# A change to a kernel

A Trainium2 kernel in raw Bass. Each change is traced through the code before it is run; then its result is given, and at the end why.

## The inputs

From the reference program:

~~~python
kernel_name = 'mk_adaln_attn_ffn_d1_seqx_r4_7d7228'
~~~

The reference program's inputs, by name, type and shape:

~~~text
x: float32 [4, 512, 256]
cond_512: float32 [4, 128]
L0_cond_down_project: float32 [256, 64]
L0_cond_down_gamma: float32 [128, 64]
L0_cond_down_beta: float32 [128, 64]
L0_cond_up_project: float32 [64, 256]
L0_cond_up_gamma: float32 [128, 256]
L0_cond_up_beta: float32 [128, 256]
L0_attn_Wp: float32 [256, 40]
L0_attn_bp: float32 [40]
L0_attn_Wv: float32 [256, 256]
L0_attn_Wo: float32 [256, 256]
L0_cond2_W_dec: float32 [128, 7710]
L0_cond2_b_dec: float32 [7710]
L0_cond2_V: float32 [30, 256]
L0_ffn_gate_w: float32 [8, 256]
L0_ffn_expert_w: float32 [8, 256, 256]
~~~

## The kernel

This version passes the check below.

~~~python
from contextlib import ExitStack
import concourse.bass as bass
from concourse import mybir
F32 = mybir.dt.float32
ALU = mybir.AluOpType
ACT = mybir.ActivationFunctionType
AX_X = mybir.AxisListType.X
P = 128
B, T, D = 4, 512, 256
TT = T // P
DC = D // P
HD = 64
H, DEPTH = 8, 5
DH = D // H
NF = 2 ** DEPTH
HG = 4
NG = H // HG
K = 30
KP = 32
E = 8
CW = 2 * P
U_COLS = D * K // 4
U_PIECE = U_COLS // 4
ROWS = 2 * CW
WARM = 8
PAIRS = [(g, 0, ((0, 0, 256), (1, 128, 128)), True, True, True) for g in range(NG)]
for _g in range(NG):
    PAIRS += [(_g, 1, ((0, 256, 256), (1, 256, 256)), False, True, False),
              (_g, 1, ((2, 256, 256), (3, 384, 128)), True, False, True)]
BP = len(PAIRS)
ALL = B * BP
BC = 2 * NG
def pair(p):
    return p // BP, PAIRS[p % BP]
def chunk(p):
    return sum(pair(i)[1][5] for i in range(p))
def width(p):
    return sum(n for _, _, n in pair(p)[1][2])
def masks(p):
    return sum(pair(i)[1][3] for i in range(p + 1))
def opening(p):
    return pair(p)[1][1] == 1 and pair(p)[1][4]
def adds(p):
    return sum(opening(i) for i in range(p + 1))
ALL_T, FIRST, SECOND = (0, 1, 2, 3), (0, 1), (2, 3)
def part(b, ts):
    return 1 if ts == FIRST else b + 2
def scaler(s):
    return "scalar" if s[2] == 0 and s[3] != SECOND else "vector"
def features(b, ts):
    return [("bias", b, ts), ("tanh", b, ts), ("feat", b, ts)]
PROLOGUE = [("gdn", (0,)), ("gup", 0), ("down", 0), ("gdn", (1, 2, 3)), ("up", 0, 0), ("up", 0, 1), ("gup", 1),
            ("VL", 0, 0), ("VL", 0, 1), *features(0, FIRST), ("VL", 0, 2), ("VL", 0, 3), ("bias", 0, SECOND),
            ("phi", 0, 0, FIRST), ("phi", 0, 1, FIRST), ("tanh", 0, SECOND), ("scores", 0), ("feat", 0, SECOND),
            ("down", 1)]
EARLY_BANK = {("gdn", (0,)): 0, ("gup", 0): 1, ("down", 0): 2, ("gdn", (1, 2, 3)): 3, ("up", 0, 0): 4, ("up", 0, 1): 5,
              ("gup", 1): 0, ("VL", 0, 0): 1, ("VL", 0, 1): 2, ("VL", 0, 2): 4, ("VL", 0, 3): 5,
              ("phi", 0, 0, FIRST): 1, ("phi", 0, 1, FIRST): 2}
def after_scores(b):
    n1, prv = b + 1, b - 1
    gaps = [[] for _ in range(BP)]
    if n1 < B:
        gaps[0] += [("up", n1, 0), ("up", n1, 1)]
        gaps[4] += [("phi", n1, 0, ALL_T), ("phi", n1, 1, ALL_T)]
    if b == 0:
        gaps[0] = [("phi", b, 0, SECOND), ("phi", b, 1, SECOND)] + gaps[0]
        gaps[1] += [("U", 1)]
        gaps[2] += [("VL", n1, 2), ("VL", n1, 3)]
        gaps[3] += [("U", 3)]
        gaps[5] += [("gup", 3), ("Uadd",)]
    elif n1 < B:
        gaps[0] += [("WoU",)] if b == 1 else []
        gaps[1] += [("zs", prv, ALL_T), ("zo", prv, 0), ("zo", prv, 1), ("VL", n1, 0), ("VL", n1, 1)]
        gaps[2] += [("VL", n1, 2), ("VL", n1, 3)]
    else:
        gaps[1] += [("zs", prv, ALL_T), ("zo", prv, 0), ("zo", prv, 1)]
        gaps[4] += [("zs", b, FIRST), ("zo", b, 0)]
    if prv >= 0:
        gaps[3] += [("zoT", prv, 0), ("zoT", prv, 1)]
    return gaps
def after_context(b):
    n1, n2, prv = b + 1, b + 2, b - 1
    gaps = [[] for _ in range(BP)]
    if b == 0:
        gaps[0] += [("U", 0)]
        gaps[1] += [("VL", n1, 0), ("VL", n1, 1)]
        gaps[2] += features(n1, ALL_T) + [("U", 2)]
        gaps[3] += [("Q",), ("gup", n2)]
        gaps[4] += [("G", 0), ("ubT",)]
        gaps[5] += [("G", 1), ("down", n2)]
    else:
        gaps[0] += [("zT", prv, ALL_T)]
        gaps[3] += [("out", prv, 0)]
        gaps[4] += [("out", prv, 1)]
        gaps[5] += [("out", prv, 2)]
    if b >= 1 and n1 < B:
        gaps[2] += features(n1, ALL_T)
    if prv >= 1:
        gaps[1] += [("out", prv - 1, 3)]
    if b >= 1 and n2 < B:
        gaps[5] += [("down", n2)]
    if b == B - 1:
        gaps[2] += [("zT", b, FIRST)]
        gaps[5] = [("zoT", b, 0), ("out", prv, 2), ("out", prv, 3)]
    return gaps
ORDER = list(PROLOGUE)
for _b in range(B):
    for _i, (_a, _c) in enumerate(zip(after_scores(_b), after_context(_b))):
        _p = _b * BP + _i
        if _p + 1 < ALL:
            ORDER += [("scores", _p + 1)]
        ORDER += _a + [("context", _p)]
        ORDER += _c
        if _p + 1 < ALL and opening(_p + 1):
            ORDER += [("add", _p + 1)]
ORDER += [("zT", B - 1, SECOND), ("out", B - 1, 0), ("zs", B - 1, SECOND), ("zo", B - 1, 1),
          ("out", B - 1, 1), ("zoT", B - 1, 1), ("out", B - 1, 2), ("out", B - 1, 3)]
NO_BANK = ("scores", "context", "add", "bias", "tanh", "feat", "Uadd", "zo")
EARLY = 6
WORK, _turns, _late = {}, [0] * EARLY, 0
for _n, _s in enumerate(s for s in ORDER if s[0] not in NO_BANK):
    if _s in EARLY_BANK:
        _k = EARLY_BANK[_s]
    else:
        _k, _late = 1 - _late % 2, _late + 1
    WORK[_s] = (_n, _k, _turns[_k])
    _turns[_k] += 1
EARLY_TURNS = [sum(k == i for k in EARLY_BANK.values()) for i in range(EARLY)]
def build(nc, x_tr, first, lift, vl, mix, bp, W_dec, b_dec, expert_tr, out_tr):
    with ExitStack() as ctx:
        def sb(name, shape, dt=F32):
            return ctx.enter_context(nc.sbuf_tensor(name, shape, dt))
        def ps(name, shape, dt=F32):
            return ctx.enter_context(nc.psum_tensor(name, shape, dt))
        def sem(name):
            return ctx.enter_context(nc.semaphore(name))
        first_sb = sb("first_sb", [P, KP + 2 * HD + DC * HD])
        cond_c = first_sb[:, 0:KP]
        gam_dn = first_sb[:, KP:KP + 2 * HD]
        dproj = first_sb[:, KP + 2 * HD:].rearrange("p (c h) -> p c h", c=DC)
        lift_sb = sb("lift_sb", [P, 3 * D])
        gam_up = lift_sb[:, 0:2 * D]
        uproj = lift_sb[:, 2 * D:3 * D]
        w_vl = sb("w_vl", [P, DC, D + H * DEPTH])
        mix_sb = sb("mix_sb", [P, 2 * DC * D + D + DC * P + DC * E])
        wo = mix_sb[:, 0:DC * D].rearrange("p (c n) -> p c n", c=DC)
        wo_t = mix_sb[:, DC * D:2 * DC * D].rearrange("p (c n) -> p c n", c=DC)
        v4 = mix_sb[:, 2 * DC * D:2 * DC * D + D]
        wt = mix_sb[:, 2 * DC * D + D:]
        bp_b = sb("bp_b", [P, H * DEPTH])
        wdec = sb("wdec", [P, (D + 1) * K])
        bdec = sb("bdec", [P, DC, K])
        bdec_row = sb("bdec_row", [B, K])
        ex_t = sb("ex_t", [P, E, DC, D])
        ident = sb("ident", [P, P])
        level = sb("level", [P, HG, NF])
        level_d = sb("level_d", [P, HG * NF])
        rootc = sb("rootc", [P, 1])
        ones = sb("ones", [P, DH])
        rank8 = sb("rank8", [P, TT, E])
        cond_b = sb("cond_b", [P, B, P])
        w_dn = sb("w_dn", [P, B, DC, HD])
        w_up = sb("w_up", [P, B, D])
        u_row = sb("u_row", [P, U_COLS + K])
        u_raw = sb("u_raw", [P, DC, B, K])
        u_w = sb("u_w", [P, DC, B, KP])
        ub_row = sb("ub_row", [B, TT, KP])
        ub_col = sb("ub_col", [P, B])
        wo_u = sb("wo_u", [P, DC, B * KP])
        q_bd = sb("q_bd", [P, TT, E])
        tiles = sb("tiles", [P, 2, HG, CW])
        gexp = sb("gexp", [P, 2, D])
        x_t = sb("x_t", [P, B, DC, T])
        act_t = sb("act_t", [P, T // 2])
        h_t = sb("h_t", [P, DC, T])
        v_sb = sb("v_sb", [P, 2, TT, D + H * DEPTH])
        logit = sb("logit", [P, TT, H * DEPTH])
        sign = sb("sign", [P, TT * H, DEPTH])
        feat = sb("feat", [P, TT * H, NF])
        phi_t = sb("phi_t", [P, 2, NG, T])
        prob = sb("prob", [P, 2, HG, ROWS])
        rden = sb("rden", [P, CW])
        ctx_t = sb("ctx_t", [P, 2, NG, T])
        z_t = sb("z_t", [P, P])
        z_nat = sb("z_nat", [P, TT, KP])
        smax = sb("smax", [P, TT])
        kmax = sb("kmax", [P, TT])
        hit = sb("hit", [P, TT, E])
        key = sb("key", [P, TT, E])
        pick = sb("pick", [P, TT, E])
        zo = sb("zo", [P, TT, E, KP])
        zo_t = sb("zo_t", [P, 2, T])
        u_dram = nc.dram_tensor("u_scratch", (B, D * K), F32, kind="Internal").ap()
        s_ps = ps("s_ps", [P, HG, ROWS])
        c_ps = [ps(f"c_ps{i}", [P, 2 * CW]) for i in range(2)]
        work = [ps(f"work{i}", [P, T]) for i in range(2)]
        work += [s_ps[:, h, :] for h in range(HG)]
        ld_first, ld_lift, ld_vl, ld_bp, ld_mix, ld_wdec, ld_bdec, ld_ex = [
            sem("ld_" + n) for n in ("first", "lift", "vl", "bp", "mix", "wdec", "bdec", "ex")]
        ld_x = [sem(f"ld_x{b}") for b in range(B)]
        ident_ready = sem("ident_ready")
        consts = sem("consts")
        wide_ready = sem("wide_ready")
        rootc_ready = sem("rootc_ready")
        filled = sem("filled")
        emptied = [sem(f"emptied{i}") for i in range(EARLY)]
        logit_ready = sem("logit_ready")
        sign_ready = sem("sign_ready")
        feat_ready = sem("feat_ready")
        scored = sem("scored")
        exped = sem("exped")
        masked = sem("masked")
        summed = sem("summed")
        added = sem("added")
        ctx_ready = sem("ctx_ready")
        u_stored = sem("u_stored")
        u_moved = sem("u_moved")
        u_ready = sem("u_ready")
        zo_ready = sem("zo_ready")
        chain_v = sem("chain_v")
        chain_p = sem("chain_p")
        stored = sem("stored")
        def full(eng, step):
            eng.wait_ge(filled, WORK[step][0] + 1)
        def done(eng, step):
            eng.wait_ge(emptied[WORK[step][1]], WORK[step][2] + 1)
        def bank(step):
            return work[WORK[step][1]]
        def empty(step):
            return emptied[WORK[step][1]]
        block = ctx.enter_context(nc.Block())
        @block.sync
        def _(sp):
            sp.dma_start(first_sb[:], first).then_inc(ld_first, 16)
            sp.dma_start(x_t[:, 0], x_tr[0].rearrange("(c p) t -> p c t", p=P)).then_inc(ld_x[0], 16)
            sp.dma_start(w_vl[:], vl.rearrange("p (c n) -> p c n", c=DC)).then_inc(ld_vl, 16)
            sp.dma_start(x_t[:, 1], x_tr[1].rearrange("(c p) t -> p c t", p=P)).then_inc(ld_x[1], 16)
            sp.dma_start(wdec[:], W_dec).then_inc(ld_wdec, 16)
            sp.dma_start(mix_sb[:], mix).then_inc(ld_mix, 16)
            sp.dma_start(ex_t[:], expert_tr.rearrange("e (c p) f -> p e c f", p=P)).then_inc(ld_ex, 16)
            for b in range(2, B):
                sp.dma_start(x_t[:, b], x_tr[b].rearrange("(c p) t -> p c t", p=P)).then_inc(ld_x[b], 16)
            for s in ORDER:
                if s == ("U", 3):
                    done(sp, s)
                    for j in range(4):
                        sp.dma_start(u_dram[:, U_COLS * j:U_COLS * (j + 1)], u_row[KP * j:KP * j + B, 0:U_COLS]
                                     ).then_inc(u_stored, 16)
                    sp.wait_ge(u_stored, 16 * 4)
                    for c in range(DC):
                        sp.dma_start(u_raw[:, c], u_dram[:, P * K * c:P * K * (c + 1)].rearrange(
                            "b (p k) -> p b k", k=K)).then_inc(u_moved, 16)
                elif s[0] == "out":
                    _, b, i = s
                    c, half = i % DC, slice(CW * (i // DC), CW * (i // DC + 1))
                    done(sp, s)
                    sp.dma_start(out_tr[b, P * c:P * (c + 1), half], x_t[:, b, c, half]).then_inc(stored, 16)
            sp.wait_ge(stored, 16 * TT * B)
        @block.gpsimd
        def _(pool):
            nc.gpsimd.memset(ident[:], 0.0).then_inc(chain_p, 1)
            pool.wait_ge(chain_p, 1)
            nc.gpsimd.affine_select(out=ident[:], in_=ident[:], compare_op=ALU.not_equal, fill=1.0, base=0,
                                    pattern=[[-1, P]], channel_multiplier=1).then_inc(ident_ready, 1)
            for m in range(DEPTH + 1):
                lo, hi = (0, 1) if m == 0 else (2 ** (m - 1), 2 ** m)
                c = (2.0 ** (1 - max(m, 1)) - 2.0 ** -DEPTH) / DEPTH
                nc.gpsimd.memset(level[:, :, lo:hi], c ** 0.5)
            for e in range(E):
                nc.gpsimd.memset(rank8[:, :, e:e + 1], float(E - e))
            nc.gpsimd.memset(feat[:, :, 0:1], 1.0)
            nc.gpsimd.memset(ones[:], 1.0)
            nc.gpsimd.memset(q_bd[:], 0.0)
            nc.gpsimd.memset(u_w[:], 0.0)
            nc.gpsimd.memset(ub_row[:], 0.0).then_inc(consts, 1)
            pool.dma_start(bp_b[:], bp.rearrange("(a n) -> a n", a=1).broadcast_to([P, H * DEPTH])
                           ).then_inc(ld_bp, 16)
            pool.dma_start(bdec[:], b_dec[0:D * K].rearrange("(c p k) -> p c k", p=P, k=K)).then_inc(ld_bdec, 16)
            pool.dma_start(bdec_row[:], b_dec[D * K:].rearrange("(a k) -> a k", a=1).broadcast_to([B, K])
                           ).then_inc(ld_bdec, 16)
            for s in ORDER:
                if s[0] == "scores" and pair(s[1])[1][3]:
                    p = s[1]
                    pool.wait_ge(exped, p + 1)
                    tri = prob[:, p % 2].rearrange("p h (s q) -> p h s q", s=2)[:, :, :, 0:P]
                    nc.gpsimd.affine_select(out=tri, in_=tri, compare_op=ALU.is_ge, fill=0.0, base=0,
                                            pattern=[[0, HG], [0, 2], [1, P]], channel_multiplier=-1
                                            ).then_inc(masked, 1)
                elif s[0] == "zo" and s[1] < B - 1:
                    _, b, hf = s
                    done(pool, ("zs", b, ALL_T))
                    for t in (2 * hf, 2 * hf + 1):
                        ins = nc.gpsimd.tensor_tensor(zo[:, t], z_nat[:, t:t + 1, :].broadcast_to([P, E, KP]),
                                                      pick[:, t, :].unsqueeze(2).broadcast_to([P, E, KP]), ALU.mult)
                    ins.then_inc(zo_ready, 1)
        @block.scalar
        def _(act):
            act.dma_start(lift_sb[:], lift).then_inc(ld_lift, 16)
            for s in ORDER:
                if s[0] == "scores":
                    p = s[1]
                    act.wait_ge(scored, p + 1)
                    if p >= 2:
                        act.wait_ge(summed, p - 1)
                        if opening(p - 2):
                            act.wait_ge(added, adds(p - 2))
                    nc.scalar.activation(prob[:, p % 2, :, 0:width(p)], s_ps[:, :, 0:width(p)], ACT.Exp
                                         ).then_inc(exped, 1)
                elif s[0] == "down":
                    full(act, s)
                    nc.scalar.activation(act_t[:], bank(s)[:, 0:T // 2], ACT.Relu).then_inc(empty(s), 1)
                elif s[0] == "VL":
                    _, b, t = s
                    full(act, s)
                    nc.scalar.copy(v_sb[:, b % 2, t, :], bank(s)[:, 0:D + H * DEPTH]).then_inc(empty(s), 1)
                elif s[0] == "tanh":
                    _, b, ts = s
                    act.wait_ge(logit_ready, part(b, ts))
                    if b >= 1:
                        act.wait_ge(feat_ready, part(b, ts) - 1)
                    nc.scalar.activation(sign[:, H * ts[0]:H * (ts[-1] + 1)],
                                         logit[:, ts[0]:ts[-1] + 1].rearrange("p t (h l) -> p (t h) l", l=DEPTH),
                                         ACT.Tanh, scale=0.5).then_inc(sign_ready, 1)
                elif s[0] == "phi" and scaler(s) == "scalar":
                    _, b, g, ts = s
                    tok = slice(P * ts[0], P * (ts[-1] + 1))
                    if b == 0:
                        act.wait_ge(rootc_ready, 1)
                    full(act, s)
                    nc.scalar.activation(phi_t[:, b % 2, g, tok], bank(s)[:, tok], ACT.Copy, scale=rootc[:]
                                         ).then_inc(empty(s), 1)
                elif s[0] == "zT":
                    _, b, ts = s
                    rows = slice(KP * ts[0], KP * (ts[-1] + 1))
                    if b == 0:
                        done(act, ("ubT",))
                    full(act, s)
                    nc.scalar.activation(z_t[rows, :], bank(s)[rows, 0:P], ACT.Identity, bias=ub_col[rows, b:b + 1]
                                         ).then_inc(empty(s), 1)
                elif s[0] == "zoT":
                    full(act, s)
                    nc.scalar.copy(zo_t[:, :, CW * s[2]:CW * (s[2] + 1)], bank(s)[:].rearrange("p (e t) -> p e t", e=2)
                                   ).then_inc(empty(s), 1)
        @block.vector
        def _(dve):
            links = [0]
            def link(ins):
                links[0] += 1
                ins.then_inc(chain_v, 1)
                dve.wait_ge(chain_v, links[0])
            def normalise(m):
                b, g, half = m // BC, m % NG, m % BC // NG
                if m >= 1:
                    dve.wait_ge(ctx_ready, m)
                link(nc.vector.reciprocal(rden[:], c_ps[m % 2][:, CW:2 * CW]))
                nc.vector.tensor_tensor(ctx_t[:, b % 2, g, CW * half:CW * (half + 1)], c_ps[m % 2][:, 0:CW], rden[:],
                                        ALU.mult).then_inc(ctx_ready, 1)
            dve.wait_ge(ld_first, 16)
            nc.vector.tensor_copy(cond_b[:], cond_c[:, 0:B].unsqueeze(2).broadcast_to([P, B, P])).then_inc(wide_ready, 1)
            dve.wait_ge(consts, 1)
            dve.wait_ge(ident_ready, 1)
            link(nc.vector.tensor_tensor(level_d[:], level[:].rearrange("p h f -> p (h f)"), ident[:], ALU.mult))
            nc.vector.reduce_sum(rootc[:], level_d[:], AX_X).then_inc(rootc_ready, 1)
            for s in ORDER:
                kind = s[0]
                if kind == "gdn":
                    g = bank(s)[:].rearrange("p (b n) -> p b n", b=B)
                    full(dve, s)
                    bs, n = slice(s[1][0], s[1][-1] + 1), len(s[1])
                    link(nc.vector.tensor_tensor(w_dn[:, bs], dproj[:].unsqueeze(1).broadcast_to([P, n, DC, HD]),
                                                 g[:, bs, 0:HD].unsqueeze(2).broadcast_to([P, n, DC, HD]), ALU.mult))
                    nc.vector.tensor_tensor(w_dn[:, bs], w_dn[:, bs],
                                            g[:, bs, HD:2 * HD].unsqueeze(2).broadcast_to([P, n, DC, HD]), ALU.add
                                            ).then_inc(empty(s), 1)
                elif kind == "gup":
                    b = s[1]
                    dve.wait_ge(ld_lift, 16)
                    full(dve, s)
                    link(nc.vector.tensor_tensor(w_up[:, b, :], uproj[:], bank(s)[:, 0:D], ALU.mult))
                    nc.vector.tensor_tensor(w_up[:, b, :], w_up[:, b, :], bank(s)[:, D:2 * D], ALU.add
                                            ).then_inc(empty(s), 1)
                elif kind == "up":
                    _, b, j = s
                    full(dve, s)
                    half = slice(T // 2 * j, T // 2 * (j + 1))
                    nc.vector.tensor_tensor(h_t[:, :, half], bank(s)[:].rearrange("p (c t) -> p c t", c=DC),
                                            x_t[:, b, :, half], ALU.add).then_inc(empty(s), 1)
                elif kind == "bias":
                    _, b, ts = s
                    span = slice(ts[0], ts[-1] + 1)
                    if ts == FIRST:
                        dve.wait_ge(ld_bp, 16)
                    if b >= 1:
                        dve.wait_ge(sign_ready, part(b, ts) - 1)
                    done(dve, ("VL", b, ts[-1]))
                    nc.vector.tensor_tensor(logit[:, span], v_sb[:, b % 2, span, D:],
                                            bp_b[:].unsqueeze(1).broadcast_to([P, len(ts), H * DEPTH]), ALU.add
                                            ).then_inc(logit_ready, 1)
                elif kind == "phi" and scaler(s) == "vector":
                    _, b, g, ts = s
                    tok = slice(P * ts[0], P * (ts[-1] + 1))
                    full(dve, s)
                    nc.vector.tensor_scalar(phi_t[:, b % 2, g, tok], bank(s)[:, tok], rootc[:], None, op0=ALU.mult
                                            ).then_inc(empty(s), 1)
                elif kind == "Q":
                    full(dve, s)
                    for j in range(TT):
                        ins = nc.vector.tensor_copy(q_bd[KP * j:KP * j + KP, j, :], bank(s)[KP * j:KP * j + KP, 0:E])
                    ins.then_inc(empty(s), 1)
                elif kind == "U":
                    m = s[1]
                    if m == 3:
                        dve.wait_ge(ld_bdec, 32)
                        full(dve, s)
                        nc.vector.tensor_tensor(ub_row[:, :, 0:K],
                                                bank(s)[0:B, U_PIECE:U_PIECE + K].unsqueeze(1).broadcast_to([B, TT, K]),
                                                bdec_row[:].unsqueeze(1).broadcast_to([B, TT, K]), ALU.add)
                    full(dve, s)
                    nc.vector.tensor_copy(u_row[:, U_PIECE * m:U_PIECE * (m + 1)], bank(s)[:, 0:U_PIECE]
                                          ).then_inc(empty(s), 1)
                elif kind == "ubT":
                    full(dve, s)
                    nc.vector.tensor_copy(ub_col[:], bank(s)[:, 0:B]).then_inc(empty(s), 1)
                elif kind == "Uadd":
                    dve.wait_ge(u_moved, 16 * DC)
                    for c in range(DC):
                        ins = nc.vector.tensor_tensor(u_w[:, c, :, 0:K], u_raw[:, c],
                                                      bdec[:, c:c + 1, :].broadcast_to([P, B, K]), ALU.add)
                    ins.then_inc(u_ready, 1)
                elif kind == "WoU":
                    full(dve, s)
                    nc.vector.tensor_copy(wo_u[:].rearrange("p c n -> p (c n)"), bank(s)[:, 0:DC * P]
                                          ).then_inc(empty(s), 1)
                elif kind == "G":
                    full(dve, s)
                    nc.vector.tensor_tensor(gexp[:, s[1], :], bank(s)[:, 0:D], v4[:], ALU.add
                                            ).then_inc(empty(s), 1)
                elif kind == "context":
                    p = s[1]
                    if pair(p)[1][5]:
                        dve.wait_ge(summed, p + 1)
                        normalise(chunk(p))
                elif kind == "add":
                    p = s[1]
                    both = prob[:, p % 2].rearrange("p h (s q) -> p h s q", s=2)
                    dve.wait_ge(exped, p + 1)
                    nc.vector.tensor_tensor(tiles[:, chunk(p) % 2], both[:, :, 0, :], both[:, :, 1, :], ALU.add
                                            ).then_inc(added, 1)
                elif kind == "zs":
                    _, b, ts = s
                    nt = len(ts)
                    span = slice(ts[0], ts[-1] + 1)
                    sc = bank(s)[:, P:P + nt * E].rearrange("p (t e) -> p t e", e=E)
                    full(dve, s)
                    if b >= 1:
                        dve.wait_ge(zo_ready, 2 * b)
                    nc.vector.tensor_copy(z_nat[:, span, :].rearrange("p t k -> p (t k)"), bank(s)[:, 0:KP * nt])
                    link(nc.vector.reduce_max(smax[:, span], sc, AX_X))
                    link(nc.vector.tensor_tensor(hit[:, span], sc,
                                                 smax[:, span].unsqueeze(2).broadcast_to([P, nt, E]), ALU.is_ge))
                    link(nc.vector.tensor_tensor(key[:, span], hit[:, span], rank8[:, span], ALU.mult))
                    link(nc.vector.reduce_max(kmax[:, span], key[:, span], AX_X))
                    nc.vector.tensor_tensor(pick[:, span], key[:, span],
                                            kmax[:, span].unsqueeze(2).broadcast_to([P, nt, E]),
                                            ALU.is_equal).then_inc(empty(s), 1)
                elif kind == "zo" and s[1] == B - 1:
                    _, b, hf = s
                    done(dve, ("zs", b, SECOND if hf else FIRST))
                    for t in (2 * hf, 2 * hf + 1):
                        ins = nc.vector.tensor_tensor(zo[:, t], z_nat[:, t:t + 1, :].broadcast_to([P, E, KP]),
                                                      pick[:, t, :].unsqueeze(2).broadcast_to([P, E, KP]), ALU.mult)
                    ins.then_inc(zo_ready, 1)
                elif kind == "out":
                    _, b, i = s
                    full(dve, s)
                    c, half = i % DC, slice(CW * (i // DC), CW * (i // DC + 1))
                    nc.vector.tensor_tensor(x_t[:, b, c, half], bank(s)[:, 0:CW], x_t[:, b, c, half], ALU.add
                                            ).then_inc(empty(s), 1)
                elif kind == "feat":
                    _, b, ts = s
                    rows = slice(H * ts[0], H * (ts[-1] + 1))
                    dve.wait_ge(sign_ready, part(b, ts))
                    if b >= 1:
                        full(dve, ("phi", b - 1, NG - 1, SECOND if b == 1 else ALL_T))
                    link(nc.vector.tensor_copy(feat[:, rows, 1:2], sign[:, rows, 0:1]))
                    for i in range(1, DEPTH):
                        n = 2 ** i
                        ins = nc.vector.tensor_tensor(feat[:, rows, n:2 * n], feat[:, rows, 0:n],
                                                      sign[:, rows, i:i + 1].broadcast_to([P, H * len(ts), n]),
                                                      ALU.mult)
                        if i < DEPTH - 1:
                            link(ins)
                    ins.then_inc(feat_ready, 1)
        @block.tensor
        def _(pe):
            def mm(o, w, r, start=True, stop=True):
                return nc.tensor.matmul(o, w, r, start=start, stop=stop, skip_group_check=True)
            def tiled(o, w, r, start, stop):
                for j in range(P // DH):
                    part = slice(DH * j, DH * (j + 1))
                    ins = mm(o[part], w[:, part], r, start=start, stop=stop)
                return ins
            def scores(p):
                b, (g, _, units, _, first, _) = pair(p)
                if p == 0:
                    for k in range(2, EARLY):
                        pe.wait_ge(emptied[k], EARLY_TURNS[k])
                else:
                    pe.wait_ge(exped, p)
                if p % BP < NG:
                    done(pe, ("phi", b, g, ALL_T if b else FIRST))
                elif b == 0 and first:
                    done(pe, ("phi", b, g, SECOND))
                for i, (kt, q0, n) in enumerate(units):
                    for h in range(HG):
                        rows = slice(NF * h, NF * (h + 1))
                        ins = mm(s_ps[:, h, CW * i:CW * i + n], phi_t[rows, b % 2, g, P * kt:P * (kt + 1)],
                                 phi_t[rows, b % 2, g, q0:q0 + n])
                ins.then_inc(scored, 1)
            def context(p):
                b, (g, half, units, diagonal, first, last) = pair(p)
                m = chunk(p)
                pe.wait_ge(exped, p + 1)
                if diagonal:
                    pe.wait_ge(masked, masks(p))
                if first and m >= 2:
                    pe.wait_ge(ctx_ready, m - 1)
                if p % BP == 0:
                    done(pe, ("VL", b, TT - 1))
                if half and last:
                    pe.wait_ge(added, adds(p))
                    for h in range(HG):
                        mm(c_ps[m % 2][DH * h:DH * (h + 1), CW:2 * CW], ones[:], tiles[:, m % 2, h, :],
                           start=False, stop=False)
                for i, (kt, q0, n) in enumerate(units):
                    lo = q0 % CW
                    for h in range(HG):
                        ins = mm(c_ps[m % 2][DH * h:DH * (h + 1), lo:lo + n],
                                 v_sb[:, b % 2, kt, DH * (HG * g + h):DH * (HG * g + h + 1)],
                                 prob[:, p % 2, h, CW * i:CW * i + n], start=(kt == 0), stop=(last and i == 1))
                    if half and first:
                        continue
                    for h in range(HG):
                        ins = mm(c_ps[m % 2][DH * h:DH * (h + 1), CW + lo:CW + lo + n], ones[:],
                                 prob[:, p % 2, h, CW * i:CW * i + n], start=False, stop=(last and i == 1))
                ins.then_inc(summed, 1)
            pe.wait_ge(ident_ready, 1)
            for _ in range(WARM):
                mm(c_ps[0][:, 0:P], ident[:], ident[:])
            for s in ORDER:
                kind = s[0]
                if kind == "scores":
                    scores(s[1])
                    continue
                if kind == "context":
                    if s[1] == 0:
                        pe.wait_ge(consts, 1)
                    context(s[1])
                    continue
                if kind in NO_BANK:
                    continue
                _, k, turn = WORK[s]
                o = bank(s)
                if turn:
                    pe.wait_ge(emptied[k], turn)
                if kind == "gdn":
                    pe.wait_ge(wide_ready, 1)
                    for b in s[1]:
                        ins = mm(o[:, P * b:P * (b + 1)], cond_b[:, b, :], gam_dn[:])
                elif kind == "gup":
                    if s[1] == 0:
                        pe.wait_ge(ld_lift, 16)
                    ins = mm(o[:], cond_b[:, s[1], :], gam_up[:])
                elif kind == "down":
                    b = s[1]
                    if b <= 1:
                        done(pe, ("gdn", (0,) if b == 0 else (1, 2, 3)))
                    pe.wait_ge(ld_x[b], 16)
                    for c in range(DC):
                        for j in range(4):
                            ins = mm(o[DH * j:DH * (j + 1), 0:T // 2], w_dn[:, b, c, DH * (j % 2):DH * (j % 2 + 1)],
                                     x_t[:, b, c, T // 2 * (j // 2):T // 2 * (j // 2 + 1)],
                                     start=(c == 0), stop=(c == DC - 1))
                elif kind == "up":
                    _, b, j = s
                    if j == 0:
                        done(pe, ("gup", b))
                        done(pe, ("down", b))
                    for c in range(DC):
                        ins = mm(o[:, T // 2 * c:T // 2 * (c + 1)], w_up[HD * j:HD * (j + 1), b, P * c:P * (c + 1)],
                                 act_t[HD * j:HD * (j + 1), :])
                elif kind == "VL":
                    _, b, t = s
                    if t == 0:
                        if b == 0:
                            pe.wait_ge(ld_vl, 16)
                        done(pe, ("up", b, 0))
                        done(pe, ("up", b, 1))
                    for c in range(DC):
                        ins = tiled(o[:, 0:D + H * DEPTH], h_t[:, c, P * t:P * (t + 1)], w_vl[:, c, :],
                                    start=(c == 0), stop=(c == DC - 1))
                elif kind == "phi":
                    _, b, g, ts = s
                    pe.wait_ge(feat_ready, part(b, ts))
                    for t in ts:
                        ins = nc.tensor.transpose(
                            o[:, P * t:P * (t + 1)],
                            feat[:, H * t + HG * g:H * t + HG * (g + 1), :].rearrange("p h f -> p (h f)"), ident[:])
                elif kind == "Q":
                    pe.wait_ge(ld_mix, 16)
                    for c in range(DC):
                        ins = mm(o[:, 0:E], wt[:, P * c:P * (c + 1)], wt[:, DC * P + E * c:DC * P + E * (c + 1)],
                                 start=(c == 0), stop=(c == DC - 1))
                elif kind == "U":
                    m = s[1]
                    if m == 0:
                        pe.wait_ge(ld_wdec, 16)
                    for j in range(4):
                        lo = U_COLS * j + U_PIECE * m
                        ins = mm(o[KP * j:KP * (j + 1), 0:U_PIECE], cond_c[:], wdec[:, lo:lo + U_PIECE])
                    if m == 3:
                        ins = mm(o[0:KP, U_PIECE:U_PIECE + K], cond_c[:], wdec[:, D * K:(D + 1) * K])
                elif kind == "ubT":
                    done(pe, ("U", 3))
                    ins = nc.tensor.transpose(o[:, 0:B], ub_row[:].rearrange("b j k -> b (j k)"), ident[0:B, 0:B])
                elif kind == "WoU":
                    pe.wait_ge(u_ready, 1)
                    pe.wait_ge(ld_mix, 16)
                    for c in range(DC):
                        for d in range(DC):
                            ins = tiled(o[:, P * c:P * (c + 1)], wo_t[:, d, P * c:P * (c + 1)],
                                        u_w[:, d].rearrange("p b k -> p (b k)"), start=(d == 0), stop=(d == DC - 1))
                elif kind == "G":
                    pe.wait_ge(ld_mix, 16)
                    pe.wait_ge(ld_ex, 16)
                    for hc in range(DC):
                        for j in range(4):
                            ins = mm(o[KP * j:KP * (j + 1), 0:D], wt[:, P * hc:P * hc + KP],
                                     ex_t[:, 4 * s[1] + j, hc, :], start=(hc == 0), stop=(hc == DC - 1))
                elif kind == "zT":
                    _, b, ts = s
                    if b == 0:
                        done(pe, ("ubT",))
                        done(pe, ("WoU",))
                    pe.wait_ge(ctx_ready, BC * b + (NG if ts == FIRST else BC))
                    for c in range(2 * DC):
                        for t in ts:
                            tok = slice(P * t, P * (t + 1))
                            w = u_w[:, c, b, :] if c < DC else wo_u[:, c - DC, KP * b:KP * (b + 1)]
                            r = x_t[:, b, c, tok] if c < DC else ctx_t[:, b % 2, c - DC, tok]
                            ins = mm(o[KP * t:KP * (t + 1), 0:P], w, r, start=(c == 0), stop=(c == 2 * DC - 1))
                elif kind == "zs":
                    _, b, ts = s
                    done(pe, ("zT", b, ts))
                    if b == 0:
                        done(pe, ("Q",))
                    rows = slice(KP * ts[0], KP * (ts[-1] + 1))
                    nc.tensor.transpose(o[:, 0:KP * len(ts)], z_t[rows, :], ident[rows, rows])
                    ins = mm(o[:, P:P + len(ts) * E], z_t[rows, :],
                             q_bd[rows, ts[0]:ts[-1] + 1].rearrange("p t e -> p (t e)"))
                elif kind == "zoT":
                    _, b, hf = s
                    pe.wait_ge(zo_ready, 2 * b + hf + 1)
                    for e in range(2):
                        for i in range(2):
                            ins = nc.tensor.transpose(
                                o[:, CW * e + P * i:CW * e + P * (i + 1)],
                                zo[:, 2 * hf + i, 4 * e:4 * e + 4, :].rearrange("p e k -> p (e k)"), ident[:])
                elif kind == "out":
                    _, b, i = s
                    if b == 0 and i == 0:
                        done(pe, ("G", 0))
                        done(pe, ("G", 1))
                    row, half = slice(P * (i % DC), P * (i % DC + 1)), slice(CW * (i // DC), CW * (i // DC + 1))
                    for c in range(2 * DC):
                        if c == DC:
                            done(pe, ("zoT", b, i // DC))
                        w = wo[:, c, row] if c < DC else gexp[:, c - DC, row]
                        r = ctx_t[:, b % 2, c, half] if c < DC else zo_t[:, c - DC, half]
                        ins = tiled(o[:, 0:CW], w, r, start=(c == 0), stop=(c == 2 * DC - 1))
                ins.then_inc(filled, 1)
def kernel(**inputs):
    import numpy as np
    import concourse.bacc as bacc
    from concourse.bass_utils import run_bass_kernel_spmd as run
    def halves(a):
        return np.concatenate([a[P * c:P * (c + 1)] for c in range(DC)], axis=1)
    def padded(a, rows):
        return np.concatenate([a, np.zeros((rows - a.shape[0], a.shape[1]), a.dtype)], axis=0)
    a = {n.removeprefix("L0_"): np.asarray(v) for n, v in inputs.items()}
    v4 = np.concatenate([padded(a["cond2_V"], KP)] * 4, axis=0)
    given = {
        "x_tr": a["x"].transpose(0, 2, 1),
        "first": np.concatenate([padded(a["cond_512"], KP).T, a["cond_down_gamma"], a["cond_down_beta"],
                                 halves(a["cond_down_project"])], axis=1),
        "lift": np.concatenate([a["cond_up_gamma"], a["cond_up_beta"],
                                np.concatenate([a["cond_up_project"]] * 2, axis=0)], axis=1),
        "vl": halves(np.concatenate([a["attn_Wv"], a["attn_Wp"]], axis=1)),
        "mix": np.concatenate([halves(a["attn_Wo"]), halves(a["attn_Wo"].T), v4, halves(v4.T),
                               halves(a["ffn_gate_w"].T)], axis=1),
        "bp": a["attn_bp"],
        "W_dec": a["cond2_W_dec"],
        "b_dec": a["cond2_b_dec"],
        "expert_tr": a["ffn_expert_w"].transpose(0, 2, 1),
    }
    nc = bacc.Bacc("TRN2", target_bir_lowering=False, num_devices=1)
    arrays, args = {}, []
    for name, laid in given.items():
        arrays["in_" + name] = np.ascontiguousarray(laid)
        args.append(nc.dram_tensor("in_" + name, laid.shape, mybir.dt.from_np(laid.dtype), kind="ExternalInput").ap())
    args.append(nc.dram_tensor("out_x", (B, D, T), F32, kind="ExternalOutput").ap())
    build(nc, *args)
    out = run(nc, [arrays], core_ids=[0]).results[0]["out_x"]
    return np.ascontiguousarray(out.transpose(0, 2, 1))
~~~

## The check

Each version is built for the chip and then run in the instruction-level simulator with its race detector on. The run must end, and the outputs must be finite and agree with the reference within bounds. A version can fail by a data race, a semaphore race, a deadlock, NaN or inf, wrong values, a read of memory that it has not written, or a refusal by the build. The simulator fills memory that was never written with NaN and refuses most reads of bytes that still belong to an earlier tile.

## Change 1, to the kernel above

~~~diff
--- before.py
+++ after.py
@@ -36,12 +36,16 @@
     return sum(pair(i)[1][5] for i in range(p))
 def width(p):
     return sum(n for _, _, n in pair(p)[1][2])
+def mixes(p):
+    return sum(pair(i)[1][3] and i < ALL - 1 for i in range(p + 1))
 def masks(p):
     return sum(pair(i)[1][3] for i in range(p + 1))
 def opening(p):
     return pair(p)[1][1] == 1 and pair(p)[1][4]
+def long(p):
+    return pair(p)[1][1] == 1 and p < ALL - 1
 def adds(p):
-    return sum(opening(i) for i in range(p + 1))
+    return sum(long(i) for i in range(p + 1))
 ALL_T, FIRST, SECOND = (0, 1, 2, 3), (0, 1), (2, 3)
 def part(b, ts):
     return 1 if ts == FIRST else b + 2
@@ -70,8 +74,8 @@
         gaps[5] += [("gup", 3), ("Uadd",)]
     elif n1 < B:
         gaps[0] += [("WoU",)] if b == 1 else []
-        gaps[1] += [("zs", prv, ALL_T), ("zo", prv, 0), ("zo", prv, 1), ("VL", n1, 0), ("VL", n1, 1)]
-        gaps[2] += [("VL", n1, 2), ("VL", n1, 3)]
+        gaps[1] += [("zs", prv, ALL_T), ("zo", prv, 0), ("zo", prv, 1), ("VL", n1, 0)]
+        gaps[2] += [("VL", n1, 2)]
     else:
         gaps[1] += [("zs", prv, ALL_T), ("zo", prv, 0), ("zo", prv, 1)]
         gaps[4] += [("zs", b, FIRST), ("zo", b, 0)]
@@ -93,10 +97,11 @@
         gaps[3] += [("out", prv, 0)]
         gaps[4] += [("out", prv, 1)]
         gaps[5] += [("out", prv, 2)]
-    if b >= 1 and n1 < B:
-        gaps[2] += features(n1, ALL_T)
     if prv >= 1:
         gaps[1] += [("out", prv - 1, 3)]
+    if b >= 1 and n1 < B:
+        gaps[1] += [("VL", n1, 1)]
+        gaps[2] += [("VL", n1, 3), *features(n1, ALL_T)]
     if b >= 1 and n2 < B:
         gaps[5] += [("down", n2)]
     if b == B - 1:
@@ -111,7 +116,7 @@
             ORDER += [("scores", _p + 1)]
         ORDER += _a + [("context", _p)]
         ORDER += _c
-        if _p + 1 < ALL and opening(_p + 1):
+        if _p + 1 < ALL and long(_p + 1):
             ORDER += [("add", _p + 1)]
 ORDER += [("zT", B - 1, SECOND), ("out", B - 1, 0), ("zs", B - 1, SECOND), ("zo", B - 1, 1),
           ("out", B - 1, 1), ("zoT", B - 1, 1), ("out", B - 1, 2), ("out", B - 1, 3)]
@@ -169,6 +174,7 @@
         wo_u = sb("wo_u", [P, DC, B * KP])
         q_bd = sb("q_bd", [P, TT, E])
         tiles = sb("tiles", [P, 2, HG, CW])
+        short = sb("short", [P, 2, HG, P])
         gexp = sb("gexp", [P, 2, D])
         x_t = sb("x_t", [P, B, DC, T])
         act_t = sb("act_t", [P, T // 2])
@@ -185,6 +191,7 @@
         z_nat = sb("z_nat", [P, TT, KP])
         smax = sb("smax", [P, TT])
         kmax = sb("kmax", [P, TT])
+        score = sb("score", [P, TT, E])
         hit = sb("hit", [P, TT, E])
         key = sb("key", [P, TT, E])
         pick = sb("pick", [P, TT, E])
@@ -212,10 +219,12 @@
         masked = sem("masked")
         summed = sem("summed")
         added = sem("added")
+        mixed = sem("mixed")
         ctx_ready = sem("ctx_ready")
         u_stored = sem("u_stored")
         u_moved = sem("u_moved")
         u_ready = sem("u_ready")
+        picked = sem("picked")
         zo_ready = sem("zo_ready")
         chain_v = sem("chain_v")
         chain_p = sem("chain_p")
@@ -286,9 +295,20 @@
                     nc.gpsimd.affine_select(out=tri, in_=tri, compare_op=ALU.is_ge, fill=0.0, base=0,
                                             pattern=[[0, HG], [0, 2], [1, P]], channel_multiplier=-1
                                             ).then_inc(masked, 1)
+                    both = prob[:, p % 2].rearrange("p h (s q) -> p h s q", s=2)
+                    pool.wait_ge(masked, masks(p))
+                    if not pair(p)[1][1]:
+                        if mixes(p) > 2:
+                            pool.wait_ge(summed, p - (1 if p % BP else BP - 1))
+                        nc.gpsimd.tensor_tensor(short[:, p % 2], both[:, :, 0, P:CW], both[:, :, 1, 0:P], ALU.add
+                                                ).then_inc(mixed, 1)
+                    elif long(p):
+                        pool.wait_ge(added, adds(p))
+                        acc = tiles[:, chunk(p) % 2, :, P:CW]
+                        nc.gpsimd.tensor_tensor(acc, acc, both[:, :, 1, 0:P], ALU.add).then_inc(mixed, 1)
                 elif s[0] == "zo" and s[1] < B - 1:
                     _, b, hf = s
-                    done(pool, ("zs", b, ALL_T))
+                    pool.wait_ge(picked, b + 1)
                     for t in (2 * hf, 2 * hf + 1):
                         ins = nc.gpsimd.tensor_tensor(zo[:, t], z_nat[:, t:t + 1, :].broadcast_to([P, E, KP]),
                                                       pick[:, t, :].unsqueeze(2).broadcast_to([P, E, KP]), ALU.mult)
@@ -302,8 +322,10 @@
                     act.wait_ge(scored, p + 1)
                     if p >= 2:
                         act.wait_ge(summed, p - 1)
-                        if opening(p - 2):
+                        if long(p - 2):
                             act.wait_ge(added, adds(p - 2))
+                        if pair(p - 2)[1][3]:
+                            act.wait_ge(mixed, mixes(p - 2))
                     nc.scalar.activation(prob[:, p % 2, :, 0:width(p)], s_ps[:, :, 0:width(p)], ACT.Exp
                                          ).then_inc(exped, 1)
                 elif s[0] == "down":
@@ -443,18 +465,26 @@
                 elif kind == "add":
                     p = s[1]
                     both = prob[:, p % 2].rearrange("p h (s q) -> p h s q", s=2)
+                    acc = tiles[:, chunk(p) % 2]
                     dve.wait_ge(exped, p + 1)
-                    nc.vector.tensor_tensor(tiles[:, chunk(p) % 2], both[:, :, 0, :], both[:, :, 1, :], ALU.add
-                                            ).then_inc(added, 1)
+                    if opening(p):
+                        nc.vector.tensor_tensor(acc, both[:, :, 0, :], both[:, :, 1, :], ALU.add).then_inc(added, 1)
+                    else:
+                        dve.wait_ge(masked, masks(p))
+                        dve.wait_ge(added, adds(p) - 1)
+                        nc.vector.tensor_tensor(acc, acc, both[:, :, 0, :], ALU.add).then_inc(added, 1)
                 elif kind == "zs":
                     _, b, ts = s
                     nt = len(ts)
                     span = slice(ts[0], ts[-1] + 1)
-                    sc = bank(s)[:, P:P + nt * E].rearrange("p (t e) -> p t e", e=E)
+                    sc = score[:, span]
                     full(dve, s)
                     if b >= 1:
                         dve.wait_ge(zo_ready, 2 * b)
                     nc.vector.tensor_copy(z_nat[:, span, :].rearrange("p t k -> p (t k)"), bank(s)[:, 0:KP * nt])
+                    nc.vector.tensor_copy(sc.rearrange("p t e -> p (t e)"), bank(s)[:, P:P + nt * E]
+                                          ).then_inc(empty(s), 1)
+                    done(dve, s)
                     link(nc.vector.reduce_max(smax[:, span], sc, AX_X))
                     link(nc.vector.tensor_tensor(hit[:, span], sc,
                                                  smax[:, span].unsqueeze(2).broadcast_to([P, nt, E]), ALU.is_ge))
@@ -462,10 +492,10 @@
                     link(nc.vector.reduce_max(kmax[:, span], key[:, span], AX_X))
                     nc.vector.tensor_tensor(pick[:, span], key[:, span],
                                             kmax[:, span].unsqueeze(2).broadcast_to([P, nt, E]),
-                                            ALU.is_equal).then_inc(empty(s), 1)
+                                            ALU.is_equal).then_inc(picked, 1)
                 elif kind == "zo" and s[1] == B - 1:
                     _, b, hf = s
-                    done(dve, ("zs", b, SECOND if hf else FIRST))
+                    dve.wait_ge(picked, B + hf)
                     for t in (2 * hf, 2 * hf + 1):
                         ins = nc.vector.tensor_tensor(zo[:, t], z_nat[:, t:t + 1, :].broadcast_to([P, E, KP]),
                                                       pick[:, t, :].unsqueeze(2).broadcast_to([P, E, KP]), ALU.mult)
@@ -527,22 +557,30 @@
                     pe.wait_ge(ctx_ready, m - 1)
                 if p % BP == 0:
                     done(pe, ("VL", b, TT - 1))
-                if half and last:
-                    pe.wait_ge(added, adds(p))
-                    for h in range(HG):
-                        mm(c_ps[m % 2][DH * h:DH * (h + 1), CW:2 * CW], ones[:], tiles[:, m % 2, h, :],
-                           start=False, stop=False)
                 for i, (kt, q0, n) in enumerate(units):
                     lo = q0 % CW
                     for h in range(HG):
                         ins = mm(c_ps[m % 2][DH * h:DH * (h + 1), lo:lo + n],
                                  v_sb[:, b % 2, kt, DH * (HG * g + h):DH * (HG * g + h + 1)],
                                  prob[:, p % 2, h, CW * i:CW * i + n], start=(kt == 0), stop=(last and i == 1))
-                    if half and first:
-                        continue
+                den = c_ps[m % 2][:, CW:2 * CW]
+                if not half:
                     for h in range(HG):
-                        ins = mm(c_ps[m % 2][DH * h:DH * (h + 1), CW + lo:CW + lo + n], ones[:],
-                                 prob[:, p % 2, h, CW * i:CW * i + n], start=False, stop=(last and i == 1))
+                        mm(den[DH * h:DH * (h + 1), 0:P], ones[:], prob[:, p % 2, h, 0:P], start=False, stop=True)
+                    pe.wait_ge(mixed, mixes(p))
+                    for h in range(HG):
+                        ins = mm(den[DH * h:DH * (h + 1), P:CW], ones[:], short[:, p % 2, h, :], start=False, stop=True)
+                elif last:
+                    if p == ALL - 1:
+                        for i, (kt, q0, n) in enumerate(units):
+                            lo = q0 % CW
+                            for h in range(HG):
+                                mm(den[DH * h:DH * (h + 1), lo:lo + n], ones[:], prob[:, p % 2, h, CW * i:CW * i + n],
+                                   start=False, stop=False)
+                    pe.wait_ge(added, adds(p))
+                    pe.wait_ge(mixed, mixes(p))
+                    for h in range(HG):
+                        ins = mm(den[DH * h:DH * (h + 1)], ones[:], tiles[:, m % 2, h, :], start=False, stop=True)
                 ins.then_inc(summed, 1)
             pe.wait_ge(ident_ready, 1)
             for _ in range(WARM):
~~~

### Trace

1. Hunks in order.
- `mixes(p)` counts diagonal pairs below `ALL - 1`. `long(p)` marks half-1 pairs except 23. `adds` now counts `long`.
- `after_scores` and `after_context`: for b = 1, 2, VL(n1,1) and VL(n1,3) move behind the contexts. ORDER gains an `add` for every long pair.
- New buffers `short` [P,2,HG,P] and `score` [P,TT,E]; new semaphores `mixed` and `picked`.
- Pool: after each mask but pair 23's, a sum into `short`, or into `tiles[..., P:CW]`. `zo` waits on `picked`.
- Scalar: exp also waits on `added` for long pairs and on `mixed` for diagonal ones.
- Vector: `add` gains an accumulating form. `zs` copies scores out of PSUM and frees the bank early; `pick` raises `picked`.
- PE: denominators come from `prob`, `short` or `tiles`, after the value matmuls.

2. Counts. Pairs 0, 1 have half 0 and are diagonal; 2, 4 open half 1; 3, 5 close it and are diagonal. BP = 6, ALL = 24. `adds` for p = 2, 3, 4, 5 gives 1, 2, 3, 4. `mixes` for 0, 1, 3, 5 gives 1, 2, 3, 4, then 5 at p = 6. At p = 23 `mixes` is 15 and `adds` equals `adds(22)` = 15. Pool raises `mixed` in the half-0 branch and for long diagonal pairs, which is the same set. Vector raises `added` once per long pair. Each has one incrementing engine, so no wait can be met by a different engine's increment.

3. Are the sums the right ones? For p = 0, `prob` holds key tile 0 for queries 0..255 in columns 0:256, and key tile 1 for queries 128..255 in 256:384. `short` = `both[:, :, 0, P:CW] + both[:, :, 1, 0:P]` is the total for queries 128..255; queries 0..127 take `prob[..., 0:P]`, which is masked. For p = 3, vector adds unit 0 over 256 columns, and pool adds unit 1 (lo = 128, n = 128) to `P:CW`. That agrees with the removed `CW + lo`. For p = 23, unit matmuls over lo 0 and 128 are added to `tiles[:, 1]` (chunk 15), which `add(22)` filled. The values match the old ones up to rounding. Columns read stay within width 384 or 512.

4. PSUM flags. All denominator matmuls have `start=False`. For half 0, the kt = 0 value matmul of each head has `start=True` in its 32-partition quadrant, clearing the bits of the whole bank there. No denominator column is written before it within the chunk. In half 1 the clear occurs in context(2); context(2) no longer writes `den`, so context(3) overwrites where bits are clear. In p = 23 the unit-0 matmul overwrites columns 0:256, unit 1 adds to 128:256, and tiles add to both. The Trainium skill's PSUM page states this rule: `first_mm` clears the bank × quadrant, and a later write without it overwrites or adds by the bit. The warm-up writes do not matter, since each chunk starts with its own clear.

5. `short` reuse. Slot 0 is written at p = 0, 6, 12, 18; slot 1 at 1, 7, 13, 19. At p = 6, `p % BP` is 0, so the wait is `summed >= 1`, meaning context(0) is done. At p = 7 it is `summed >= 6`, covering context(1). At p = 18 it is `summed >= 13`, covering context(12). The first two uses have no earlier reader. PE reads after `pe.wait_ge(mixed, mixes(p))`. Closed.

6. `prob` reuse. exp(p) overwrites slot p % 2 after `summed >= p - 1`, `added >= adds(p - 2)` for a long pair, and `mixed >= mixes(p - 2)` for a diagonal one. With p = 5: summed 4, added 2, mixed 3, which are PE, `add(3)` and the pool sum. With p = 4 (p − 2 = 2) pool never read the slot. Masked bytes: vector `add(3)` waits `masked >= 3`, and pool waits `masked >= masks(p)` before its own reads, which also covers the warning that Pool instructions do not order one another.

7. `tiles`. `add(2)` writes slot 0; `add(3)` waits `added >= 1`, so its same-engine read is covered. Pool waits `added >= 2`, then updates `P:CW`. PE waits `added >= 2` and `mixed >= 3`. The next writer, `add(8)` (chunk 6, slot 0), follows normalise of chunk 2, which waited `summed >= 4`. That wait covers the PE read and, through `mixed`, the pool write.

8. Can pool deadlock? Pool at scores(3) waits for `add(3)`, which is later in ORDER. Between them stand VL, context(2), features or zT(3,FIRST), U(2). No pool `zo` lies there: those are in `after_scores` gap 1. context(2) does not enter the `last` branch, so it does not wait on `mixed`. Vector's `masked` wait is met before pool blocks. For scores(5): context(4) likewise has no denominator. In batch 3, zs(3,FIRST) and zo(3,0) lie between scores(23) and context(22), but pair 23 is not long. zs(3,FIRST) waits `zo_ready >= 6`, raised by pool earlier, at gap 1. Between scores(21) and `add(21)` there is zT(3,FIRST), which needs `ctx_ready` from chunks 12 and 13 only. Every other new wait looks back in ORDER: scores(7) needs context(5), and exp(p) needs steps of p − 2. No cycle forms.

9. Moved VL steps. VL(n1,3) now stands right before features(n1), and `bias` waits `done(dve, ("VL", b, ts[-1]))`, on act's copy. act's copy waits only on `filled`. `v_sb[:, n1 % 2]` was last read by batch b − 1 contexts; PE issues and completes in order before VL's matmul, so `full(act, s)` covers it. `h_t` is rewritten by the next batch's `up`, whose `full` follows VL(n1,3) on PE. WORK turns are recomputed from ORDER, so the changed banks carry their own waits.

10. `zs`. The score copy raises `emptied`, and `done(dve, s)` makes `score` visible before `reduce_max`. Does early release expose the `z_nat` copy's PSUM read? It stands ahead of the score copy, and the PSUM page calls VectorE's queue strict FIFO, with `ins.then_inc` on the last of several copies relied on in `Q` too; that is not proof of completion order, but DVE does not start an op before its pipe drains. The bank reads are therefore done first. `hit` no longer touches PSUM. Rewriting `score` next batch follows linked reads.

11. `picked`: batches 0 to 2 raise it to 1, 2, 3, then zs(3,FIRST) to 4 and zs(3,SECOND) to 5. Pool waits b + 1; vector waits `B + hf` = 4 and 5. Overwriting `zo` against zoT(b−1): `picked` follows `full(zs b)`, which PE fills after zoT(b−1). Closed.

12. Legality and space. Pool operands are all SBUF; vector reads one PSUM input per copy. All SBUF tensors sum to 44,059 words, 176,236 bytes per partition, against about 208 KiB. PSUM is unchanged at 8 banks.

13. No fault was met. The riskiest new access is pool's in-place update of `tiles[..., P:CW]`, closed by `pool.wait_ge(added, adds(p))` before it and `pe.wait_ge(mixed, mixes(p))` after it. The forecast is that the version passes, with the residual risk in step 10's completion order.

Verdict before the run: it passes the check (chance of passing: 88 in 100).

### Result

The version passed the check.

## Why change 1 passed

A near version failed with a data race:

~~~text
RaceCondition: Single-core race (core 0)
READ(prob) without proper synchronization with prior op WRITE(prob) which is Pool instruction #34, but this READ is only synchronized with Pool instructions through #33.
Prior Instruction I-140 :  PL TensorScalarAffineSelect wait:S[exped]>=4 out=[dt.float32@prob_set+2048:[[4096, 128], [256, 8], [1, 128]]] in=[R[Pool_zero], dt.float32@prob_set+2048:[[4096, 128], [256, 8], [1, 128]]] base=0 pattern=[[0, 4], [0, 2], [1, 128]] channel_multiplier=-1 compare_op=AluOpType.is_ge fill_value=nan  update:S[masked]++1
[cut]
~~~

From that version to this one:

~~~diff
--- before.py
+++ after.py
@@ -44,5 +44,5 @@
     return pair(p)[1][1] == 1 and pair(p)[1][4]
 def long(p):
-    return pair(p)[1][1] == 1
+    return pair(p)[1][1] == 1 and p < ALL - 1
 def adds(p):
     return sum(long(i) for i in range(p + 1))
@@ -298,10 +298,10 @@
                     both = prob[:, p % 2].rearrange("p h (s q) -> p h s q", s=2)
                     pool.wait_ge(masked, masks(p))
-                    if not long(p):
+                    if not pair(p)[1][1]:
                         if mixes(p) > 2:
                             pool.wait_ge(summed, p - (1 if p % BP else BP - 1))
                         nc.gpsimd.tensor_tensor(short[:, p % 2], both[:, :, 0, P:CW], both[:, :, 1, 0:P], ALU.add
                                                 ).then_inc(mixed, 1)
-                    elif p < ALL - 1:
+                    elif long(p):
                         pool.wait_ge(added, adds(p))
                         acc = tiles[:, chunk(p) % 2, :, P:CW]
@@ -471,4 +471,5 @@
                         nc.vector.tensor_tensor(acc, both[:, :, 0, :], both[:, :, 1, :], ALU.add).then_inc(added, 1)
                     else:
+                        dve.wait_ge(masked, masks(p))
                         dve.wait_ge(added, adds(p) - 1)
                         nc.vector.tensor_tensor(acc, acc, both[:, :, 0, :], ALU.add).then_inc(added, 1)
@@ -572,7 +573,9 @@
                 elif last:
                     if p == ALL - 1:
-                        for h in range(HG):
-                            mm(den[DH * h:DH * (h + 1), P:CW], ones[:], prob[:, p % 2, h, CW:CW + P],
-                               start=False, stop=False)
+                        for i, (kt, q0, n) in enumerate(units):
+                            lo = q0 % CW
+                            for h in range(HG):
+                                mm(den[DH * h:DH * (h + 1), lo:lo + n], ones[:], prob[:, p % 2, h, CW * i:CW * i + n],
+                                   start=False, stop=False)
                     pe.wait_ge(added, adds(p))
                     pe.wait_ge(mixed, mixes(p))
~~~

The easiest place to break is the new accumulating branch of `add`. In the kernel before the change, vector summed only opening pairs, which are not diagonal. Masked bytes reached only the PE, behind `pe.wait_ge(masked, masks(p))`. Now `add(3)` reads `both[:, :, 0, :]`, whose columns 0:P Pool rewrites in place with `affine_select`. Both are released by the same exp: Pool waits `exped >= 4`, and vector waits `exped >= 4` plus `added >= 1`, which says nothing about Pool. `dve.wait_ge(masked, masks(p))`, with `masks(3) = 3`, supplies the order.

The near version lacked that line. Its message names the prior write as I-140, an affine select on `prob` waiting `S[exped]>=4` at `prob_set+2048`. That is slot 1 (4 × 512 elements per slot), so p = 3. The reader's instruction is cut off; it is likely vector's `add(3)`, since PE waits on `masked` and Pool waits before its own sum. The rule, from the message, is that a read must be synchronized with the other engine's prior write.

The other risks close too. Pool updates `P:CW` of `tiles` only after `pool.wait_ge(added, adds(p))`, and PE waits for both `added` and `mixed`. `short` is rewritten only after a `summed` wait covering its last reader.

The trace in hindsight. Step 6 decided it: it states that `add(3)` waits `masked >= 3`. Step 13 ranked Pool's update of `tiles` as riskier, but that does not undo the closure.

Step 4 is false in "context(2) no longer writes `den`": the removed lines already skipped it with `if half and first: continue`.

Step 10 is false in "DVE does not start an op before its pipe drains": the VectorE page says a next op that is not held starts earlier, and that the DRAIN is no visibility fence. The simulator pass settles step 10's doubt for the checker only; on a chip it is not run.

To carry over. When a change gives a second engine a read of a buffer that another engine masks in place, check that the new reader waits on the mask's semaphore and not only on the producer that releases both.
